# A change to a kernel

A Trainium2 kernel in raw Bass. Each change is traced through the code before it is run; then its result is given, and at the end why.

## The inputs

From the reference program:

~~~python
kernel_name = 'mk_lm_tower_d1_tok_ids768_r4_d7879d'
~~~

The reference program's inputs, by name, type and shape:

~~~text
x: int32 [8, 256]
L0_tok_emb_table: float32 [50257, 64]
L0_tok_spos0: float32 [3, 64]
L0_tok_spos1: float32 [3, 64]
L0_attn_gamma_in: float32 [192]
L0_attn_beta_in: float32 [192]
L0_attn_W_in: float32 [192, 768]
L0_attn_conv_w: float32 [384, 3]
L0_attn_conv_b: float32 [384]
L0_attn_x_proj_w: float32 [2, 384, 44]
L0_attn_dt_w: float32 [2, 12, 384]
L0_attn_dt_b: float32 [2, 384]
L0_attn_A_log: float32 [2, 384, 16]
L0_attn_D_skip: float32 [2, 384]
L0_attn_merge_w: float32 [2]
L0_attn_gamma_out: float32 [384]
L0_attn_beta_out: float32 [384]
L0_attn_W_out: float32 [384, 192]
L0_ffn_router_w: float32 [8, 192]
L0_ffn_probe_w: float32 [24, 192]
L0_ffn_router_emb: float32 [8, 24]
L0_ffn_fatigue: float32 [8]
L0_ffn_energy: float32 [8]
L0_ffn_w_fast1: float32 [8, 192, 768]
L0_ffn_w_slow1: float32 [8, 192, 768]
L0_ffn_h_fast1: float32 [8, 192, 768]
L0_ffn_m_gate1: float32 [8]
L0_ffn_b1: float32 [8, 768]
L0_ffn_w_fast2: float32 [8, 768, 192]
L0_ffn_w_slow2: float32 [8, 768, 192]
L0_ffn_h_fast2: float32 [8, 768, 192]
L0_ffn_m_gate2: float32 [8]
L0_ffn_b2: float32 [8, 192]
~~~

## The kernel

This version passes the check below. Parts that the changes do not touch are left out, as marked.

~~~python
import concourse.bass as bass
from concourse import mybir
from contextlib import ExitStack
FP32 = mybir.dt.float32
BF16 = mybir.dt.bfloat16
I32 = mybir.dt.int32
U32 = mybir.dt.uint32
ALU = mybir.AluOpType
ACT = mybir.ActivationFunctionType
AX = mybir.AxisListType
P = 128
BATCH, SEQ = 8, 256
TOK = BATCH * SEQ
TILES = TOK // P
SUB = 64
NPOS = 3
C = 192
KT, KC = 2, C // 2
DI = 384
DB = DI // P
NS = 16
RANK = 12
GT = 512
NG = TOK // GT
TG = GT // P
SG = GT // SEQ
# ... lines 27 to 33 stand in the diff
RC = E + DR + 1 + E
EPS = 1e-5
CH_CONV, CH_CB, CH_DTB, CH_ALOG, CH_D = 0, 3, 4, 6, 38
CH = 40
SHIFT = P.bit_length() - 1
# ... lines 39 to 43 left out
GATE_W = 2 * TG * DI
class Steps:
    def __init__(self, eng, sem, base=0):
        self.eng, self.sem, self.base, self.n = eng, sem, base, 0
    def __call__(self, ins):
        ins.then_inc(self.sem, 1)
# ... lines 50 to 52 left out
    def then(self, ins):
        self(ins)
        self.wait()
def build(nc, tok, emb, spos, pos, chan, w_in, gb_in, xproj, dt_w, gb_out, w_out, merge, w_route, emb_t,
          energy, fatigue, gates12, b1, b2, wf1, ws1, hf1, wf2, ws2, hf2, gates_dram, b_rows, x_rows, y_rows, out):
    ctx = ExitStack()
    with ctx:
        def sb(name, shape, dt=FP32):
            return ctx.enter_context(nc.sbuf_tensor(name, shape, dt))
        def sem(name):
            return ctx.enter_context(nc.semaphore(name))
        tok_sb = sb("tok_sb", [P, TILES], I32)
# ... lines 65 to 70 left out
        gb_in_sb = sb("gb_in_sb", [KC, KT, 2])
        merge_sb = sb("merge_sb", [P, 2])
        row_scale = sb("row_scale", [96, 1])
        w_route_sb = sb("w_route_sb", [KC, KT, RC])
# ... lines 75 to 78 left out
        b2_sb = sb("b2_sb", [E, C])
        eps_sb = sb("eps_sb", [P, 1])
        zeros = sb("zeros", [P, QN, SG])
# ... lines 82 to 86 left out
        before = sb("before", [P, P])
# ... lines 88 to 94 left out
        ln_in = sb("ln_in", [P, TILES, C])
        ln_flat = ln_in[:].rearrange("p a b -> p (a b)")
        resid = sb("resid", [P, TILES, C])
        stats = sb("stats", [P, TILES, 6])
        mv = sb("mv", [P, TILES, 2])
        rs = sb("rs", [P, TILES])
        mv2 = sb("mv2", [P, TILES, 2])
        rs2 = sb("rs2", [P, TILES])
        nt1 = sb("nt1", [P, TILES])
# ... lines 104 to 115 left out
        used = [0]
        def cut(shape, dt=FP32, parts=P):
            n = 1
            for s in shape:
                n *= s
            words = n if dt != BF16 else n // 2
            assert used[0] + words <= ARENA, used[0]
            v = arena[0:parts, used[0]:used[0] + words]
            used[0] += words
            if dt != FP32:
                v = v.bitcast(dt)
            if len(shape) == 2:
                v = v.rearrange("p (a b) -> p a b", b=shape[1])
            if len(shape) == 3:
                v = v.rearrange("p (a b c) -> p a b c", b=shape[1], c=shape[2])
            if len(shape) == 4:
                v = v.rearrange("p (a b c d) -> p a b c d", b=shape[1], c=shape[2], d=shape[3])
            return v
        u_all = [cut([DB, GT]) for _ in range(NG)]
        y_all = [m.rearrange("p a b -> p (a b)").rearrange("p (t d) -> p t d", d=DI) for m in u_all]
        temps = used[0]
        dt_all = [[cut([DB, GT]) for _ in range(2)] for _ in range(NG)]
        c_all = cut([NG, GT], BF16, parts=96)
        fronts = used[0]
        b_bc = [cut([QN, GT]) for _ in range(2)]
        decay = [cut([QN, GT]) for _ in range(DECAYS)]
        state = [cut([QN, GT]) for _ in range(STATES)]
        prod = [cut([QN, GT]) for _ in range(2)]
        dtu = [ln_flat[:, DB * GT * d:DB * GT * (d + 1)].rearrange("p (b t) -> p b t", b=DB) for d in range(2)]
        used[0] = temps
        conv = [cut([DB, GT]) for _ in range(2)]
        sz = [cut([TG, DI]) for _ in range(2)]
        gate_in = [cut([2, TG, DI]) for _ in range(2)]
        used[0] = fronts
        w_in_sb = cut([KT, 2 * DI], parts=KC)
        pos_sb = cut([2, C])
        spos_sb = cut([2, NPOS, SUB])
        w_probe = cut([C], parts=DR)
        w_x = cut([DB, P])
        dt_w_sb = cut([DI], parts=64)
        gb_out_sb = cut([2, DI])
        after_params = used[0]
        rows = cut([TILES, SUB])
        sel_d = cut([TILES, 2, NPOS])
        sel_e = cut([TILES, 2, NPOS])
        sel_w = cut([TILES, 2, NPOS])
# ... lines 162 to 176 stand in the diff
        HOT_B, HOT_A = TOP * TILES * P // 2, TOP * TILES * SLOTS
        hot_b = slot_flat[:, 0:HOT_B].bitcast(BF16).rearrange("p (a b) -> p a b", b=P)
        hot_a = slot_flat[:, HOT_B:HOT_B + HOT_A].bitcast(BF16).rearrange("p (a h b) -> p a h b", b=SLOTS, h=2)
        is_slot = slot_flat[:, HOT_B + HOT_A:HOT_B + 2 * HOT_A].rearrange("p (a b) -> p a b", b=SLOTS)
        w1_at = used[0]
        w1 = cut([E, KT, H], parts=KC + 1)
        w2_at = used[0]
        w2 = cut([E, HB, C])
        raw1 = [cut([KT, H], parts=KC) for _ in range(3)]
        raw2 = [cut([HB, C]) for _ in range(3)]
        slot_x_t = [cut([KT, P], parts=KC + 1) for _ in range(2)]
        x_cur = [cut([C]) for _ in range(2)]
        routed = cut([TILES, RC])
        w_out_sb = cut([DB, C])
        rt = {n: cut([TILES, E]) for n in ("a", "b", "logit", "top", "hot0", "hot1", "gate", "f")}
        rt_i = cut([TILES, E], U32)
        rt_sq = cut([TILES, DR])
        tables = used[0]
        rt_1 = {n: sb("rt1_" + n, [P, TILES]) for n in ("n2", "n", "m", "r", "tp", "d", "e", "s", "g0", "g1")}
        w2_flat = w2.rearrange("p a b c -> p (a b c)")
        def y_back(g):
            return w2_flat[:, TG * TOP * C * g:TG * TOP * C * (g + 1)].rearrange("p (t c) -> p t c", t=TG)
        LATE = E // 2
        used[0] = w1_at + LATE * KT * H
        gate_even, gate_odd = (cut([2, TG, DI]) for _ in range(2))
        assert used[0] <= w2_at
        used[0] = temps
        gate_back = [cut([2, TG, DI]), gate_odd, gate_even, gate_odd]
        used[0] = w2_at + LATE * HB * C
        y_t = [cut([DB, GT]) for _ in range(2)]
        x_g = [cut([TG, C]) for _ in range(2)]
        assert used[0] <= w2_at + E * HB * C
        x_g_t = [ln_flat[0:KC, KT * GT * i:KT * GT * (i + 1)].rearrange("p (k t) -> p k t", k=KT) for i in range(2)]
# ... lines 210 to 215 left out
        used[0] = tables
        B2_BANKS, B2_AT = (3, 4, 5, 6, 7, 0, 1, 2), P
        where_f, slot_f, place_f = (cut([TOP, TILES]) for _ in range(3))
        where_i, slot_i, place_i = (cut([TOP, TILES], I32) for _ in range(3))
        past = cut([SLOTS, E], parts=1)
        past_n = cut([SLOTS], parts=1)
        slot_expert = cut([SLOTS], I32, parts=1)
        cnt_i, cnt_s = (cut([E], I32) for _ in range(2))
        n_slots, end_slot, base_row = (cut([E]) for _ in range(3))
# ... lines 225 to 228 left out
        src_row = cut([SLOTS], I32)
        dst_row = cut([SLOTS], I32)
        ps = ctx.enter_context(nc.psum_tensor("ps", [P, 8, 512], FP32))
        Y, BCAST = 0, 3
        y_ps = ps[:, Y:Y + DB, :].rearrange("p a b -> p (a b)")
# ... lines 234 to 240 stand in the diff
        s_setup_v = sem("setup_vector")
        v_step = sem("vector_step")
        a_step = sem("scalar_step")
        p_step = sem("pool_step")
        s_sel_d = sem("select_logits_ready")
        s_sel_e = sem("select_exp_ready")
        s_sel_w = sem("select_weights_ready")
        s_cp = sem("row_copied")
        s_mix1 = sem("second_mix_ready")
        s_ln = sem("variance_ready")
        s_rstd = sem("rstd_ready")
        s_lnin = sem("ln_in_ready")
        s_res = sem("resid_ready")
        s_nega = sem("decay_rate_exp_ready")
        s_xn = sem("xn_ready")
        s_xn_ps = sem("xn_transposed")
        s_xn_t = sem("xn_t_ready")
        s_xi = sem("xi_ready")
        s_z = sem("z_ready")
        s_sz = sem("sz_ready")
        s_conv = sem("conv_ready")
        s_u = sem("u_ready")
# ... lines 263 to 343 left out
        FRONT_LOADS, PAR_LOADS = 2, 22
# ... lines 345 to 350 left out
        def _(sp):
            sp.dma_start(tok_sb[:], tok).then_inc(s_tok, 16)
            sp.dma_start(spos_sb.rearrange("p a b c -> p (a b c)"), spos.to_broadcast([P, 2 * NPOS * SUB])).then_inc(s_front, 16)
            sp.dma_start(pos_sb, pos).then_inc(s_front, 16)
            sp.wait_ge(s_setup_v, 1)
            loads = [(chan_sb[:], chan), (w_in_sb, w_in), (gb_in_sb[:], gb_in),
                     (dt_w_sb[0:RANK, :], dt_w[0]), (dt_w_sb[32:32 + RANK, :], dt_w[1]),
                     (merge_sb[:], merge.to_broadcast([P, 2])),
                     (gb_out_sb.rearrange("p a b -> p (a b)"), gb_out.to_broadcast([P, 2 * DI]))]
            for d in range(2):
                loads.append((row_scale[64 + NS * d:64 + NS * (d + 1), :], merge[:, d:d + 1].to_broadcast([NS, 1])))
                for at, first, n in ((32 * d, 0, RANK), (64 + NS * d, RANK, NS), (96 + NS * d, RANK + NS, NS)):
                    loads.append((w_x[:, :, at:at + n], xproj[:, d, :, first:first + n]))
            loads += [(w_route_sb[:, :, 0:E + DR], w_route), (emb_t_sb[:], emb_t[0:DR, 0:E]), (w_probe, emb_t[0:DR, E:E + C]),
                      (energy_sb[:], energy.to_broadcast([P, E])), (fatigue_sb[:], fatigue.to_broadcast([P, E])),
                      (mg_sb[:].rearrange("p a b -> p (a b)"), gates12.to_broadcast([P, 2 * E])),
                      (b2_sb[:], b2)]
            assert len(loads) == PAR_LOADS, len(loads)
            for dst, src in loads:
                sp.dma_start(dst, src).then_inc(s_par, 16)
# ... lines 371 to 383 left out
            def load_b(G, d):
                sp.dma_start(b_bc[d].rearrange("p n t -> p (n t)"),
                             b_rows[d, bass.ds(QN * G, QN), :].rearrange("(o n) t -> o (n t)", o=1).to_broadcast([P, QN * GT])).then_inc(s_b_ld[d], 16)
# ... lines 387 to 400 left out
            def load_first(e):
                for k, src in enumerate((wf1, ws1, hf1)):
                    sp.dma_start(raw1[k], src[bass.ds(e, 1), :, :, :].rearrange("e p a b -> (e p) a b")).then_inc(s_raw1, 16)
            def load_second(e):
                for k, src in enumerate((wf2, ws2, hf2)):
                    sp.dma_start(raw2[k], src[bass.ds(e, 1), :, :, :].rearrange("e p a b -> (e p) a b")).then_inc(s_raw2, 16)
# ... lines 407 to 415 left out
            for g in range(NG):
                sp.dma_start(y_back(g), y_rows[TOP * GT * g:TOP * GT * (g + 1), :].rearrange("(t p k) c -> p t (k c)", p=P, k=TOP)).then_inc(s_back[g], 16)
            for g in range(NG):
                sp.wait_ge(s_final, g + 1)
                sp.dma_start(out[GT * g:GT * (g + 1), :].rearrange("(t p) c -> p t c", p=P), resid[:, TG * g:TG * (g + 1), :]).then_inc(s_store, 16)
            sp.wait_ge(s_store, 16 * NG)
        @block.gpsimd
        def _(pool):
            g_ = nc.gpsimd
            st = Steps(pool, p_step)
# ... lines 426 to 432 stand in the diff
            g_.affine_select(out=ident[:], in_=ident[:], compare_op=ALU.not_equal, fill=1.0, base=0,
                             pattern=[[-1, P]], channel_multiplier=1).then_inc(s_ident, 1)
            for r in range(3):
                st.then(g_.affine_select(out=pick[:], in_=pick[:], compare_op=ALU.not_equal, fill=1.0, base=-32 * r,
                                         pattern=[[-1, 32]], channel_multiplier=1))
            st(g_.memset(before[:], 1.0))
            st(g_.iota(iota_i[:], pattern=[[1, E]], base=0, channel_multiplier=0))
            st(g_.iota(iota_pi[:], pattern=[[1, P]], base=0, channel_multiplier=0))
            st(g_.iota(row_ii[:], pattern=[[1, TOP], [TOP * P, TILES]], base=1, channel_multiplier=TOP))
            st(g_.iota(spare_i[:], pattern=[[P, SLOTS]], base=TOP * TOK + 1, channel_multiplier=1))
# ... lines 443 to 466 stand in the diff
                if g >= 2:
                    pool.wait_ge(s_gate_st[g % 2], 16)
                for i in range(2):
                    last = g_.tensor_tensor(gate_in[g % 2][:, i], sz[g % 2], gb_out_sb[:, i:i + 1, :].to_broadcast([P, TG, DI]), ALU.mult)
                last.then_inc(s_gate_in, 1)
            for n in range(2 * NG):
                pool.wait_ge(s_c, n + 1)
                g_.tensor_tensor(sp_pos[n % SP], sp_pos[n % SP], sp_w[n % SP], ALU.subtract).then_inc(s_rc, 1)
            pool.wait_ge(s_dt, 2 * NG)
            with pool.Fori(0, NG) as g:
                for q in range(NQ):
                    for k in range(PER_QUAD):
                        i = PER_QUAD * q + k
                        d, blk = divmod(k, DB)
# ... lines 481 to 484 left out
                        g_.tensor_tensor(state[i % STATES], dtu[d][:, blk:blk + 1, :].to_broadcast([P, QN, GT]),
                                         b_bc[d], ALU.mult).then_inc(s_in, 1)
            def combine(e):
                for raw, w, parts, row, loaded, made in ((raw1, w1, KC, 0, s_raw1, s_w1), (raw2, w2, P, 1, s_raw2, s_w2)):
                    f, s, h = (m.rearrange("p a b -> p (a b)") for m in raw)
                    n = w.shape[2] * w.shape[3]
                    flat = w.rearrange("p e a b -> p (e a b)")[0:parts]
                    pool.wait_ge(loaded, 48 * (e + 1))
                    st.then(g_.tensor_tensor(s, s, mg_sb[0:parts, row, e:e + 1].to_broadcast([parts, n]), ALU.mult))
                    st.then(g_.tensor_tensor(s, s, f, ALU.add))
                    g_.tensor_tensor(flat[:, n * e:n * (e + 1)], s, h, ALU.add).then_inc(made, 1)
            def gather(first, end):
                for s in range(first, end):
                    g_.indirect_dma_start(out=slot_rows[:, s, :], out_offset=None, in_=x_rows,
                                          in_offset=bass.IndirectOffsetOnAxis(ap=src_row[:, s:s + 1].bitcast(U32), axis=0)).then_inc(s_gather, 16)
# ... lines 500 to 512 left out
            for s in range(SLOTS):
                pool.wait_ge(s_y, s + 1)
                g_.indirect_dma_start(out=y_rows, out_offset=bass.IndirectOffsetOnAxis(ap=dst_row[:, s:s + 1].bitcast(U32), axis=0),
                                      in_=slot_rows[:, s, :], in_offset=None).then_inc(s_scatter, 16)
            pool.wait_ge(s_scatter, 16 * SLOTS)
        @block.vector
        def _(dve):
# ... lines 520 to 527 left out
            def moments(src, t0, n, m, done):
                for t in range(n):
                    st(v.bn_stats(stats[:, t0 + t, :], src(t)))
                st.wait()
                for t in range(n):
                    last = v.bn_aggr(m[:, t0 + t, :], stats[:, t0 + t, :])
                last.then_inc(done, 1)
            def newton(t0, n, m, root):
                var, r, a, b = m[:, t0:t0 + n, 1], root[:, t0:t0 + n], nt1[:, t0:t0 + n], nt2[:, t0:t0 + n]
                st.then(v.tensor_tensor(a, r, r, ALU.mult))
# ... lines 538 to 584 stand in the diff
                for t in range(TG):
                    i = g * TG + t
                    last = v.tensor_scalar(xn[g % 2][:, t, :], ln_in[:, i, :], rs2[:, i:i + 1], None, ALU.mult)
                last.then_inc(s_xn, 1)
            def constants():
# ... lines 590 to 597 left out
                st(v.tensor_copy(row_id[:], row_ii[:]))
                st(v.tensor_copy(spare[:], spare_i[:]))
                st.then(v.tensor_scalar(row_lo_i[:], row_ii[:], 63, None, ALU.bitwise_and))
                st.then(v.tensor_copy(row_lo[:], row_lo_i[:]))
                st(v.tensor_tensor(row_hi[:], row_id[:], row_lo[:], ALU.subtract))
# ... lines 603 to 620 stand in the diff
                    if g >= 2:
                        dve.wait_ge(s_u, DB * (g - 2) + blk + 1)
                    cv = conv[g % 2][:, blk, :].rearrange("p (s t) -> p s t", t=SEQ)
                    bank = ps[:, 2 + blk, :]
                    xi = bank.rearrange("p (s t) -> p s t", t=SEQ)
                    st.then(v.tensor_scalar(conv[g % 2][:, blk, :], bank, chan_sb[:, blk, 1:2], chan_sb[:, blk, CH_CB:CH_CB + 1],
                                            ALU.mult, ALU.add))
                    st.then(v.scalar_tensor_tensor(cv[:, :, 1:SEQ], xi[:, :, 0:SEQ - 1], chan_sb[:, blk, 0:1],
# ... lines 629 to 639 stand in the diff
            def split_c(g):
                hi, mid, lo = c_parts[g % 2]
                bank = ps[96:P, 0, :]
                dve.wait_ge(s_lb_ps, g + 1)
                if g >= 2:
                    dve.wait_ge(s_stack[g % 2], 48)
                st.then(v.tensor_copy(hi, bank))
                st.then(v.tensor_tensor(c_rest, bank, hi, ALU.subtract))
                st.then(v.tensor_copy(mid, c_rest))
                v.tensor_tensor(lo, c_rest, mid, ALU.subtract).then_inc(s_split, 1)
            def correction(n):
# ... lines 651 to 653 left out
                v.scalar_tensor_tensor(w, w, -1.0, e, ALU.add, ALU.subtract).then_inc(s_c, 1)
            def dt_sum(n):
                dt = dt_all[n // 2][n % 2]
                dve.wait_ge(s_l, n + 1)
                dve.wait_ge(s_rc, n + 1)
                v.tensor_tensor(dt, sp_pos[n % SP], dt, ALU.add).then_inc(s_dt, 1)
            def times_u(g, d):
                words = DB * GT
# ... lines 662 to 667 stand in the diff
                        dve.wait_ge(s_split, n // 2)
                    split_c(n // 2)
                correction(n)
# ... lines 671 to 677 stand in the diff
                    times_u(0, 1)
            dve.sem_inc(s_mul, MUL0)
            dve.sem_inc(s_scan, PER_QUAD)
            dt_sum(2 * NG - 1)
            dve.wait_ge(s_dt, 2 * NG)
# ... lines 683 to 716 left out
            def gate_y(g):
                dve.wait_ge(s_gate_ld[g], 16)
                for t in range(TG):
                    i = TG * g + t
                    st(v.scalar_tensor_tensor(y_all[g][:, t, :], y_all[g][:, t, :], mv[:, i, 0:1], gate_back[g][:, 0, t, :],
                                              ALU.subtract, ALU.mult))
                st.wait()
                for t in range(TG):
                    i = TG * g + t
                    last = v.scalar_tensor_tensor(y_all[g][:, t, :], y_all[g][:, t, :], rs[:, i:i + 1], gate_back[g][:, 1, t, :],
                                                  ALU.mult, ALU.add)
                last.then_inc(s_yn, 1)
            def add_layer(g):
                dve.wait_ge(s_o_ps, g + 1)
                part = resid[:, TG * g:TG * (g + 1), :]
                v.tensor_tensor(part.rearrange("p (a b) c -> p a (b c)", b=2), part.rearrange("p (a b) c -> p a (b c)", b=2),
                                ps[:, 3:5, 0:2 * C], ALU.add).then_inc(s_added, 1)
                dve.wait_ge(s_added, g + 1)
                moments(lambda t: resid[:, TG * g + t, :], TG * g, TG, mv2, s_ln2)
            def norm_x(g):
                dve.wait_ge(s_rstd2, g + 1)
                newton(TG * g, TG, mv2, rs2)
# ... lines 739 to 741 left out
                for t in range(TG):
                    i = TG * g + t
                    last = v.tensor_scalar(x_g[g % 2][:, t, :], resid[:, i, :], mv2[:, i, 0:1], rs2[:, i:i + 1], ALU.subtract, ALU.mult)
# ... lines 745 to 748 left out
            v.tensor_copy(w_route_sb[:, :, E + DR + 1:RC], ps[0:KC, 7, E:(1 + KT) * E].rearrange("p (k e) -> p k e", k=KT)).then_inc(s_wr, 1)
            dve.wait_ge(s_rstd_y, 1)
            newton(0, TG * (NG - 1), mv, rs)
            gate_y(0)
            dve.wait_ge(s_yv, NG)
            moments(lambda t: y_all[NG - 1][:, t, :], TG * (NG - 1), TG, mv, s_ln_y)
            for g in range(NG):
                if g + 1 == NG - 1:
                    dve.wait_ge(s_rstd_y, 2)
                    newton(TG * (NG - 1), TG, mv, rs)
# ... lines 759 to 766 left out
            st(v.tensor_reduce(rt_1["n2"][:], rt_sq, AX.X, ALU.add))
# ... lines 768 to 773 left out
            st(v.reciprocal(rt_1["r"][:], rt_1["m"][:]))
            st(v.reciprocal(gain_1[:], gain_r[:]))
            st(v.tensor_scalar(rt_1["tp"][:], routed[:, :, E + DR], 0.02 / C, None, ALU.mult))
            st(v.tensor_scalar(gain_p[:], gain[:], 1.0, None, ALU.add))
            st(v.tensor_tensor(bias_e[:], energy_sb[:], fatigue_sb[:], ALU.subtract))
            st.wait()
            def by_tile(m):
                return m[:].unsqueeze(2).to_broadcast([P, TILES, E])
# ... lines 782 to 796 left out
            v.tensor_tensor(rt_1["d"][:], rt["top"][:, :, 1], rt["top"][:, :, 0], ALU.subtract).then_inc(s_gd, 1)
            st.wait()
            st.then(v.tensor_copy(rt["f"], rt_i))
            st(v.tensor_tensor(rt["hot0"], by_expert(iota_e), rt["f"][:, :, 0:1].to_broadcast([P, TILES, E]), ALU.is_equal))
            st(v.tensor_tensor(rt["hot1"], by_expert(iota_e), rt["f"][:, :, 1:2].to_broadcast([P, TILES, E]), ALU.is_equal))
# ... lines 802 to 805 left out
            st.then(v.reciprocal(rt_1["g0"][:], rt_1["s"][:]))
# ... lines 807 to 816 left out
            st.then(v.tensor_scalar(cnt_i, run_tot[:, :, TILES - 1], float(P - 1), None, ALU.add))
# ... lines 818 to 820 left out
            st(v.tensor_tensor(past, iota_p[0:1, 0:SLOTS].unsqueeze(2).to_broadcast([1, SLOTS, E]),
                               end_slot[0:1, :].unsqueeze(1).to_broadcast([1, SLOTS, E]), ALU.is_ge))
            st.then(v.tensor_tensor(base_row, end_slot, n_slots, ALU.subtract))
            st(v.tensor_scalar(base_row, base_row, float(P), None, ALU.mult))
            st.then(v.tensor_tensor(offs, run_tot, tot, ALU.subtract))
            st.then(v.tensor_tensor(offs, offs, base_row.unsqueeze(2).to_broadcast([P, E, TILES]), ALU.add))
# ... lines 827 to 832 left out
            for k in range(TOP):
                st(v.tensor_reduce(where_f[:, k, :], picked[k], AX.X, ALU.add))
            st.then(v.tensor_reduce(past_n, past, AX.X, ALU.add))
            st(v.tensor_scalar(slot_expert, past_n, float(E - 1), None, ALU.min))
# ... lines 837 to 841 left out
            def each(m, n):
                return m.rearrange("p k t -> p (k t)").unsqueeze(2).to_broadcast([P, TOP * TILES, n])
            st.then(v.tensor_tensor(is_slot, iota_p[:, 0:SLOTS].unsqueeze(1).to_broadcast([P, TOP * TILES, SLOTS]), each(slot_f, SLOTS), ALU.is_equal))
            for h, part in enumerate((row_hi, row_lo)):
                st(v.tensor_tensor(hot_a[:, :, h, :], is_slot, each(part[:], SLOTS), ALU.mult))
            v.tensor_tensor(hot_b, iota_p[:].unsqueeze(1).to_broadcast([P, TOP * TILES, P]), each(place_f, P), ALU.is_equal).then_inc(s_place, 1)
# ... lines 848 to 857 left out
            for i in range(2):
                last = v.memset(slot_x_t[i][KC:KC + 1, KT - 1, :], 1.0)
            last.then_inc(s_one, 1)
            for first, bank, n in ((5, 0, 3), (0, 3, 5)):
                part = resid[:, 2 * first:2 * (first + n), :].rearrange("p (a b) c -> p a (b c)", b=2)
                last = v.tensor_tensor(part, part, ps[:, bank:bank + n, B2_AT:B2_AT + 2 * C], ALU.add)
# ... lines 864 to 868 left out
            def keep(s):
                dve.wait_ge(s_o2, s + 1)
                row = slot_rows[:, bass.ds(s, 1), :].rearrange("p a c -> p (a c)") if not isinstance(s, int) else slot_rows[:, s, :]
                v.tensor_copy(row, ps[:, 3, 0:C]).then_inc(s_y, 1)
# ... lines 873 to 878 left out
            for g in range(NG):
# ... lines 880 to 882 left out
                for k in range(TOP):
                    for t in range(TG):
                        i = g * TG + t
                        last = v.scalar_tensor_tensor(resid[:, i, :], y_back(g)[:, t, C * k:C * k + C], rt_1[f"g{k}"][:, i:i + 1],
                                                      resid[:, i, :], ALU.mult, ALU.add)
# ... lines 888 to 893 left out
        def _(act):
            a = nc.scalar
            a.preload_act_table_set("natural_log_exp_and_others")
            st = Steps(act, a_step)
            def rstd(t0, n, m, root, ready, k, done):
                act.wait_ge(ready, k)
# ... lines 900 to 940 stand in the diff
                    act.wait_ge(s_b_st[g % 2], 32)
                a.activation(lb[g % 2], ps[0:96, 0, :], ACT.Copy, scale=row_scale[:]).then_inc(s_lb, 1)
            a.preload_act_table_set("natural_log_exp_and_others")
            keep_lb(0)
            for g in range(NG):
                for d in range(2):
# ... lines 947 to 949 left out
                    if n == 0:
                        act.wait_ge(s_u, NG * DB)
# ... lines 952 to 957 left out
                    for blk in range(DB):
                        act.wait_ge(s_dt_ps, DB * n + blk + 1)
                        bias = chan_sb[:, blk, CH_DTB + d:CH_DTB + d + 1]
                        bank = ps[:, DT_BANK + DB * d + blk, :]
                        st(a.activation(dt[:, blk, :], bank, ACT.Abs, bias=bias))
                        a.activation(sp_pos[n % SP][:, blk, :], bank, ACT.Relu, bias=bias).then_inc(s_pos, 1)
                    st.wait()
                    a.activation(sp_e[n % SP], dt, ACT.Exp, scale=-1.0).then_inc(s_e, 1)
# ... lines 966 to 968 left out
                    a.activation(dt, sp_e[n % SP], ACT.Ln, bias=1.0).then_inc(s_l, 1)
            def exps(k, g, G):
                d, blk = divmod(k, DB)
# ... lines 972 to 975 left out
                for n in range(QN):
                    q = G - NQ * g
                    scale = neg_a[:, blk, d, bass.ds(q * QN + n, 1)]
                    a.activation(out_b[:, n, :, lo:hi], src[:, :, lo:hi], ACT.Exp, scale=scale)
                a.activation(out_b[:, :, :, 0 if d == 0 else SEQ - 1], zeros[:], ACT.Copy).then_inc(s_decay, 1)
            def keep_y(g):
                act.wait_ge(s_sum, SUM0 + NQ * PER_QUAD * (g + 1))
                for t in range(TG):
                    last = a.activation(y_all[g][:, t, :], y_ps[:, DI * t:DI * (t + 1)], ACT.Copy, accum_out=y_sum[:, TG * g + t:TG * g + t + 1])
                last.then_inc(s_yv, 1)
            def moments_y(g):
                tiles = slice(TG * g, TG * (g + 1))
                act.wait_ge(s_yv, g + 1)
                st(a.activation(mv[:, tiles, 0], y_sum[:, tiles], ACT.Copy, scale=1.0 / DI))
                st.then(a.activation(y_neg[:, tiles], y_sum[:, tiles], ACT.Copy, scale=-1.0 / DI))
                for t in range(TG):
                    i = TG * g + t
                    st(a.activation(ps[:, 7, P:P + DI], y_all[g][:, t, :], ACT.Square, bias=y_neg[:, i:i + 1], accum_out=y_sq[:, i:i + 1]))
                    st.wait()
                a.activation(mv[:, tiles, 1], y_sq[:, tiles], ACT.Copy, scale=1.0 / DI).then_inc(s_ln_y, 1)
# ... lines 996 to 999 left out
            for g in range(NG):
# ... lines 1001 to 1006 left out
                if g == NG - 1:
                    rstd(0, TG * g, mv, rs, s_ln_y, g, s_rstd_y)
# ... lines 1009 to 1018 left out
            rstd(TG * (NG - 1), TG, mv, rs, s_ln_y, NG, s_rstd_y)
            def keep_y_t(g):
# ... lines 1021 to 1023 left out
                a.activation(y_t[g % 2], ps[:, 0:DB, :], ACT.Copy).then_inc(s_yt, 1)
# ... lines 1025 to 1027 left out
            def route(g):
                act.wait_ge(s_xg, g + 1)
                act.dma_start(x_rows[GT * g:GT * (g + 1), :].rearrange("(t p) c -> p t c", p=P), x_g[g % 2]).then_inc(s_xs[g % 2], 16)
# ... lines 1031 to 1033 left out
                a.activation(x_g_t[g % 2], ps[0:KC, 5:5 + KT, :], ACT.Copy).then_inc(s_xg_t, 1)
            def keep_routed(g):
                act.wait_ge(s_r_ps, g + 1)
                a.activation(routed[:, TG * g:TG * (g + 1), :],
                             ps[:, 7, :].rearrange("p (t c) -> p t c", t=TG)[:, :, 0:RC], ACT.Copy).then_inc(s_r, 1)
            keep_y_t(0)
            for g in range(NG):
# ... lines 1041 to 1044 left out
                rstd(TG * g, TG, mv2, rs2, s_ln2, g + 1, s_rstd2)
# ... lines 1046 to 1054 left out
            act.dma_start(w1[KC:KC + 1, :, 1, :], b1).then_inc(s_bias, 16)
# ... lines 1056 to 1060 left out
            a.activation(rt_1["e"][:], rt_1["d"][:], ACT.Exp).then_inc(s_ge, 1)
            for part in range(4):
                act.wait_ge(s_gt_ps, part + 1)
                a.activation(gate_t[:, GT * part:GT * (part + 1)], ps[0:E, 3 + part, :], ACT.Copy).then_inc(s_gt, 1)
            def copy_x(s, half):
# ... lines 1066 to 1068 left out
                a.activation(x_cur[half], slot_rows[:, bass.ds(s, 1), :].rearrange("p a c -> p (a c)"), ACT.Copy).then_inc(s_xc, 1)
            def keep_x_t(s, half):
# ... lines 1071 to 1073 left out
                a.activation(slot_x_t[half][0:KC], ps[0:KC, 2, 0:KT * P].rearrange("p (k t) -> p k t", t=P), ACT.Copy).then_inc(s_xt, 1)
# ... lines 1075 to 1095 left out
        def _(pe):
            t_ = nc.tensor
            mm = t_.matmul
            def transpose(o, src, parts, start=True):
                return mm(o, src, ident[0:parts, 0:parts], start=start, stop=True, is_transpose=True, skip_group_check=True)
            pe.wait_ge(s_ident, 1)
            pe.wait_ge(s_par, 16 * (PAR_LOADS))
            def norm_transposes(g):
                pe.wait_ge(s_xn, g + 1)
                for t in range(TG):
# ... lines 1106 to 1130 stand in the diff
                    pe.wait_ge(s_lb, g)
                    pe.wait_ge(s_split, g)
                for blk in range(DB):
                    last = mm(ps[:, 0, :], w_x[:, blk, :], u_all[g][:, blk, :], start=blk == 0, stop=blk == DB - 1)
                last.then_inc(s_lb_ps, 1)
            projections(0)
            pe.wait_ge(s_conv, NG * DB)
            pe.wait_ge(s_sz, NG * TG)
            for g in range(NG):
                pe.wait_ge(s_lb, g + 1)
                for d in range(2):
                    for blk in range(DB):
                        if g:
                            pe.wait_ge(s_pos, DB * (2 * (g - 1) + d) + blk + 1)
                        mm(ps[:, DT_BANK + DB * d + blk, :], dt_w_sb[32 * d:32 * d + RANK, P * blk:P * blk + P],
# ... lines 1146 to 1148 left out
            def c_rows(g, G, d):
                pe.wait_ge(s_mul, DB * (2 * G + d) + MUL0)
                for n in range(QN):
                    j = (G - NQ * g) * QN + n + NS * d
                    last = mm(ps[:, BCAST + n, :], pick[:, bass.ds(j, 1)].to_broadcast([96, P]), c_all[:, g, :], start=True, stop=True)
# ... lines 1154 to 1163 left out
            def skip_term(g, tiles):
                for t in tiles:
                    for blk in range(DB):
                        c = t * DB + blk
                        mm(y_ps[:, P * c:P * c + P], u_all[g][:, blk, P * t:P * t + P], skip[:, blk, :], start=False, stop=True,
# ... lines 1169 to 1188 left out
            mm(ps[:, 7, 0:E], ones[0:DR, :], emb_sq[:], start=True, stop=True)
            for k in range(KT):
                last = mm(ps[0:KC, 7, (1 + k) * E:(2 + k) * E], w_probe[:, KC * k:KC * k + KC], emb_t_sb[:], start=True, stop=True)
# ... lines 1192 to 1210 left out
            def out_product(g):
# ... lines 1212 to 1214 left out
                for t in range(TG):
                    for blk in range(DB):
                        last = mm(ps[:, 3 + t // 2, C * (t % 2):C * (t % 2) + C], y_t[g % 2][:, blk, P * t:P * t + P], w_out_sb[:, blk, :],
                                  start=blk == 0, stop=blk == DB - 1)
                last.then_inc(s_o_ps, 1)
            def route(g):
# ... lines 1221 to 1223 left out
                for t in range(TG):
                    for k in range(KT):
                        last = transpose(ps[0:KC, 5 + k, P * t:P * t + P], x_g[g % 2][:, t, KC * k:KC * k + KC], P)
# ... lines 1227 to 1230 left out
                for t in range(TG):
                    for k in range(KT):
                        last = mm(ps[:, 7, P * t:P * t + RC], x_g_t[g % 2][:, k, P * t:P * t + P], w_route_sb[:, k, :],
# ... lines 1234 to 1246 left out
            mm(ps[:, 1, 0:TILES * E], ones[:], hot_cols, start=True, stop=True).then_inc(s_cnt, 1)
# ... lines 1248 to 1374 left out
~~~

## The check

Each version is built for the chip and then run in the instruction-level simulator with its race detector on. The run must end, and the outputs must be finite and agree with the reference within bounds. A version can fail by a data race, a semaphore race, a deadlock, NaN or inf, wrong values, a read of memory that it has not written, or a refusal by the build. The simulator fills memory that was never written with NaN and refuses most reads of bytes that still belong to an earlier tile.

## Change 1, to the kernel above

~~~diff
--- before.py
+++ after.py
@@ -27,7 +27,6 @@
 NQ, QN = 4, 4
 E, H = 8, 768
 HB = H // P
-HT = TILES // 2
 STATES, DECAYS = 4, 3
 SP = 3
 DR = 24
@@ -162,15 +161,15 @@
         sel_m = cut([TILES, 2])
         sel_s = cut([TILES, 2])
         sel_r = cut([TILES, 2])
-        mix = [cut([HT, SUB]) for _ in range(2)]
+        mix = [cut([TG, SUB]) for _ in range(2)]
         used[0] = after_params
         lb = [cut([GT], parts=96) for _ in range(2)]
         c_rest = cut([GT])[96:P]
         c_parts = [[cut([GT], BF16)[96:P] for _ in range(3)] for _ in range(2)]
         sp_pos, sp_e, sp_w = zip(*[[cut([DB, GT]) for _ in range(3)] for _ in range(SP)])
-        used[0] -= 3 * DB * GT
+        used[0] -= 2 * TG * C + NG * KT * GT
         xn = [cut([TG, C]) for _ in range(2)]
-        xn_t = [cut([KT, GT], parts=KC) for _ in range(2)]
+        xn_t = [cut([KT, GT], parts=KC) for _ in range(NG)]
         used[0] = 0
         slot_rows = cut([SLOTS, C])
         slot_flat = slot_rows.rearrange("p a b -> p (a b)")
@@ -234,7 +233,7 @@
         s_tok = sem("tokens_loaded")
         s_front = sem("front_loaded")
         s_par = sem("params_loaded")
-        s_rows = [sem("rows_gathered_0"), sem("rows_gathered_1")]
+        s_rows = [sem(f"rows_gathered_{i}") for i in range(NG)]
         s_ln_in = sem("layer_norm_variance_ready")
         s_rstd_in = sem("layer_norm_rstd_ready")
         s_ident = sem("ident_ready")
@@ -426,7 +425,7 @@
             pool.wait_ge(s_tok, 16)
             for t in range(TILES):
                 g_.indirect_dma_start(out=rows[:, t, :], out_offset=None, in_=emb,
-                                      in_offset=bass.IndirectOffsetOnAxis(ap=tok_sb[:, t:t + 1].bitcast(U32), axis=0)).then_inc(s_rows[t // HT], 16)
+                                      in_offset=bass.IndirectOffsetOnAxis(ap=tok_sb[:, t:t + 1].bitcast(U32), axis=0)).then_inc(s_rows[t // TG], 16)
             st(g_.memset(ident[:], 0.0))
             st(g_.memset(pick[:], 0.0))
             st.wait()
@@ -443,24 +442,26 @@
             st.wait()
             g_.affine_select(out=before[:], in_=before[:], compare_op=ALU.is_ge, fill=0.0, base=-1,
                              pattern=[[1, P]], channel_multiplier=-1).then_inc(s_ident, 1)
-            pool.wait_ge(s_sel_w, 2)
             pool.wait_ge(s_front, 16 * FRONT_LOADS)
-            half = slice(HT, TILES)
-            dst = ln_in[:, half, 2 * SUB:3 * SUB]
-            for k in range(NPOS):
-                o = dst if k == 0 else mix[1]
-                st.then(g_.tensor_tensor(o, spos_sb[:, 1:2, k, :].to_broadcast([P, HT, SUB]),
-                                         sel_w[:, half, 1, k:k + 1].to_broadcast([P, HT, SUB]), ALU.mult))
-                if k:
-                    ins = g_.tensor_tensor(dst, dst, mix[1], ALU.add)
-                    if k == NPOS - 1:
-                        ins.then_inc(s_mix1, 1)
-                    else:
-                        st.then(ins)
-            for h in range(2):
-                half = slice(HT * h, HT * (h + 1))
-                pool.wait_ge(s_lnin, h + 1)
-                g_.tensor_tensor(resid[:, half, :], resid[:, half, :], ln_in[:, half, :], ALU.add).then_inc(s_res, 1)
+            for g in range(1, NG):
+                pool.wait_ge(s_sel_w, g + 1)
+                part = slice(TG * g, TG * (g + 1))
+                dst = ln_in[:, part, 2 * SUB:3 * SUB]
+                for k in range(NPOS):
+                    o = dst if k == 0 else mix[1]
+                    st.then(g_.tensor_tensor(o, spos_sb[:, 1:2, k, :].to_broadcast([P, TG, SUB]),
+                                             sel_w[:, part, 1, k:k + 1].to_broadcast([P, TG, SUB]), ALU.mult))
+                    if k:
+                        ins = g_.tensor_tensor(dst, dst, mix[1], ALU.add)
+                        if k == NPOS - 1:
+                            ins.then_inc(s_mix1, 1)
+                            pool.wait_ge(s_mix1, g)
+                        else:
+                            st.then(ins)
+            for g in range(NG):
+                part = slice(TG * g, TG * (g + 1))
+                pool.wait_ge(s_lnin, g + 1)
+                g_.tensor_tensor(resid[:, part, :], resid[:, part, :], ln_in[:, part, :], ALU.add).then_inc(s_res, 1)
             pool.wait_ge(s_par, 16 * PAR_LOADS)
             for g in range(NG):
                 pool.wait_ge(s_sz, TG * (g + 1))
@@ -538,47 +539,47 @@
                 st.then(v.scalar_tensor_tensor(b, var, EPS, a, ALU.add, ALU.mult))
                 st.then(v.tensor_scalar(a, b, -0.5, 1.5, ALU.mult, ALU.add))
                 st.then(v.tensor_tensor(r, r, a, ALU.mult))
-            def select(h):
-                half = slice(HT * h, HT * (h + 1))
-                dve.wait_ge(s_rows[h], 16 * HT)
-                six = rows[:, half, 0:2 * NPOS].rearrange("p t (i k) -> p t i k", k=NPOS)
-                st.then(v.tensor_reduce(sel_m[:, half], six, AX.X, ALU.max))
-                v.tensor_tensor(sel_d[:, half], six, sel_m[:, half].unsqueeze(3).to_broadcast([P, HT, 2, NPOS]), ALU.subtract).then_inc(s_sel_d, 1)
-                dve.wait_ge(s_sel_e, h + 1)
-                st.then(v.tensor_reduce(sel_s[:, half], sel_e[:, half], AX.X, ALU.add))
-                st.then(v.reciprocal(sel_r[:, half], sel_s[:, half]))
-                v.tensor_tensor(sel_w[:, half], sel_e[:, half], sel_r[:, half].unsqueeze(3).to_broadcast([P, HT, 2, NPOS]), ALU.mult).then_inc(s_sel_w, 1)
-                dve.wait_ge(s_sel_w, h + 1)
+            def select(g):
+                part = slice(TG * g, TG * (g + 1))
+                dve.wait_ge(s_rows[g], 16 * TG)
+                six = rows[:, part, 0:2 * NPOS].rearrange("p t (i k) -> p t i k", k=NPOS)
+                st.then(v.tensor_reduce(sel_m[:, part], six, AX.X, ALU.max))
+                v.tensor_tensor(sel_d[:, part], six, sel_m[:, part].unsqueeze(3).to_broadcast([P, TG, 2, NPOS]), ALU.subtract).then_inc(s_sel_d, 1)
+                dve.wait_ge(s_sel_e, g + 1)
+                st.then(v.tensor_reduce(sel_s[:, part], sel_e[:, part], AX.X, ALU.add))
+                st.then(v.reciprocal(sel_r[:, part], sel_s[:, part]))
+                v.tensor_tensor(sel_w[:, part], sel_e[:, part], sel_r[:, part].unsqueeze(3).to_broadcast([P, TG, 2, NPOS]), ALU.mult).then_inc(s_sel_w, 1)
+                dve.wait_ge(s_sel_w, g + 1)
                 dve.wait_ge(s_front, 16 * FRONT_LOADS)
-            def mix_in(h, i):
-                half = slice(HT * h, HT * (h + 1))
-                dst = ln_in[:, half, SUB * (i + 1):SUB * (i + 2)]
+            def mix_in(g, i):
+                part = slice(TG * g, TG * (g + 1))
+                dst = ln_in[:, part, SUB * (i + 1):SUB * (i + 2)]
                 for k in range(NPOS):
                     o = dst if k == 0 else mix[0]
-                    st.then(v.tensor_tensor(o, spos_sb[:, i:i + 1, k, :].to_broadcast([P, HT, SUB]),
-                                            sel_w[:, half, i, k:k + 1].to_broadcast([P, HT, SUB]), ALU.mult))
+                    st.then(v.tensor_tensor(o, spos_sb[:, i:i + 1, k, :].to_broadcast([P, TG, SUB]),
+                                            sel_w[:, part, i, k:k + 1].to_broadcast([P, TG, SUB]), ALU.mult))
                     if k:
                         st.then(v.tensor_tensor(dst, dst, mix[0], ALU.add))
-            def embed(h):
-                half = slice(HT * h, HT * (h + 1))
-                dve.wait_ge(s_cp, h + 1)
+            def embed(g):
+                part = slice(TG * g, TG * (g + 1))
+                dve.wait_ge(s_cp, g + 1)
                 st.then(v.scalar_tensor_tensor(
-                    resid[:, half, :].rearrange("p (b t) c -> p b (t c)", t=2), ln_in[:, half, :].rearrange("p (b t) c -> p b (t c)", t=2),
-                    float(C) ** 0.5, pos_sb.rearrange("p t c -> p (t c)").unsqueeze(1).to_broadcast([P, BATCH // 2, 2 * C]),
+                    resid[:, part, :].rearrange("p (b t) c -> p b (t c)", t=2), ln_in[:, part, :].rearrange("p (b t) c -> p b (t c)", t=2),
+                    float(C) ** 0.5, pos_sb.rearrange("p t c -> p (t c)").unsqueeze(1).to_broadcast([P, SG, 2 * C]),
                     ALU.mult, ALU.add))
-                moments(lambda t: resid[:, HT * h + t, :], HT * h, HT, mv, s_ln)
-            def norm_twice(h):
-                half = slice(HT * h, HT * (h + 1))
-                dve.wait_ge(s_rstd, h + 1)
-                newton(HT * h, HT, mv, rs)
-                st.then(v.tensor_tensor(nt1[:, half], rs[:, half], rs[:, half], ALU.mult))
-                v.tensor_tensor(mv2[:, half, 1], mv[:, half, 1], nt1[:, half], ALU.mult).then_inc(s_ln_in, 1)
-                for t in range(HT * h, HT * (h + 1)):
+                moments(lambda t: resid[:, TG * g + t, :], TG * g, TG, mv, s_ln)
+            def norm_twice(g):
+                part = slice(TG * g, TG * (g + 1))
+                dve.wait_ge(s_rstd, g + 1)
+                newton(TG * g, TG, mv, rs)
+                st.then(v.tensor_tensor(nt1[:, part], rs[:, part], rs[:, part], ALU.mult))
+                v.tensor_tensor(mv2[:, part, 1], mv[:, part, 1], nt1[:, part], ALU.mult).then_inc(s_ln_in, 1)
+                for t in range(TG * g, TG * (g + 1)):
                     last = v.tensor_scalar(ln_in[:, t, :], resid[:, t, :], mv[:, t, 0:1], rs[:, t:t + 1], ALU.subtract, ALU.mult)
                 last.then_inc(s_lnin, 1)
-                dve.wait_ge(s_lnin, h + 1)
-                dve.wait_ge(s_rstd_in, h + 1)
-                newton(HT * h, HT, mv2, rs2)
+                dve.wait_ge(s_lnin, g + 1)
+                dve.wait_ge(s_rstd_in, g + 1)
+                newton(TG * g, TG, mv2, rs2)
             def norm_in(g):
                 if g >= 2:
                     dve.wait_ge(s_xn_ps, g - 1)
@@ -603,18 +604,16 @@
                 for blk in range(DB):
                     last = v.tensor_scalar(skip[:, blk, :], ident[:], d_merged[:, blk:blk + 1], None, ALU.mult)
                 last.then_inc(s_skip, 1)
-            select(0)
-            mix_in(0, 0)
-            mix_in(0, 1)
-            embed(0)
-            norm_twice(0)
-            norm_in(0)
-            norm_in(1)
-            select(1)
-            mix_in(1, 0)
-            dve.wait_ge(s_mix1, 1)
-            embed(1)
-            dve.wait_ge(s_par, 16 * PAR_LOADS)
+            def begin(g):
+                select(g)
+                mix_in(g, 0)
+                if g == 0:
+                    mix_in(g, 1)
+                else:
+                    dve.wait_ge(s_mix1, g)
+                embed(g)
+                norm_twice(g)
+                norm_in(g)
             def convolve(g):
                 for blk in range(DB):
                     dve.wait_ge(s_xi, DB * g + blk + 1)
@@ -629,11 +628,13 @@
                                                    cv[:, :, 1:SEQ], ALU.mult, ALU.add))
                     v.scalar_tensor_tensor(cv[:, :, 0:SEQ - 1], xi[:, :, 1:SEQ], chan_sb[:, blk, 2:3],
                                            cv[:, :, 0:SEQ - 1], ALU.mult, ALU.add).then_inc(s_conv, 1)
-            norm_twice(1)
+            begin(0)
+            begin(1)
+            begin(2)
+            dve.wait_ge(s_par, 16 * PAR_LOADS)
             convolve(0)
-            norm_in(2)
+            begin(3)
             convolve(1)
-            norm_in(3)
             constants()
             convolve(2)
             convolve(3)
@@ -662,6 +663,7 @@
                 dt = arena[:, bass.ds(g * (2 * words) + (temps + d * words), words)]
                 u = arena[:, bass.ds(g * words, words)]
                 v.tensor_tensor(dtu[d].rearrange("p b t -> p (b t)"), dt, u, ALU.mult).then_inc(s_x, 1)
+            dve.wait_ge(s_xn_ps, NG)
             for n in range(2 * NG):
                 if n % 2 == 0:
                     if n:
@@ -671,7 +673,7 @@
                 if n:
                     dt_sum(n - 1)
                 if n == 4:
-                    dve.wait_ge(s_res, 2)
+                    dve.wait_ge(s_res, NG)
                     dve.wait_ge(s_xn_ps, NG)
                     dve.wait_ge(s_dt, n)
                     times_u(0, 0)
@@ -900,41 +902,52 @@
                 st.then(a.activation(nt2[:, t0:t0 + n], m[:, t0:t0 + n, 1], ACT.Ln, bias=eps_sb[:]))
                 a.activation(root[:, t0:t0 + n], nt2[:, t0:t0 + n], ACT.Exp, scale=-0.5).then_inc(done, 1)
             act.wait_ge(s_setup_v, 1)
-            def select_exp(h):
-                half = slice(HT * h, HT * (h + 1))
-                act.wait_ge(s_sel_d, h + 1)
-                a.activation(sel_e[:, half], sel_d[:, half], ACT.Exp).then_inc(s_sel_e, 1)
-                a.activation(ln_in[:, half, 0:SUB], rows[:, half], ACT.Copy).then_inc(s_cp, 1)
-            def norm_roots(h):
-                rstd(HT * h, HT, mv, rs, s_ln, h + 1, s_rstd)
-                rstd(HT * h, HT, mv2, rs2, s_ln_in, h + 1, s_rstd_in)
+            def select_exp(g):
+                part = slice(TG * g, TG * (g + 1))
+                act.wait_ge(s_sel_d, g + 1)
+                a.activation(sel_e[:, part], sel_d[:, part], ACT.Exp).then_inc(s_sel_e, 1)
+                a.activation(ln_in[:, part, 0:SUB], rows[:, part], ACT.Copy).then_inc(s_cp, 1)
+            def norm_roots(g):
+                rstd(TG * g, TG, mv, rs, s_ln, g + 1, s_rstd)
+                rstd(TG * g, TG, mv2, rs2, s_ln_in, g + 1, s_rstd_in)
+            def keep_xn_t(g):
+                act.wait_ge(s_xn_ps, g + 1)
+                for k in range(KT):
+                    a.activation(xn_t[g][:, k, :], ps[0:KC, k, :], ACT.Identity, scale=gb_in_sb[:, k, 0:1],
+                                 bias=gb_in_sb[:, k, 1:2]).then_inc(s_xn_t, 1)
             select_exp(0)
             norm_roots(0)
-            act.wait_ge(s_par, 16 * (PAR_LOADS))
+            select_exp(1)
+            act.wait_ge(s_par, 16 * PAR_LOADS)
+            keep_xn_t(0)
+            norm_roots(1)
+            select_exp(2)
+            keep_xn_t(1)
+            norm_roots(2)
+            select_exp(3)
+            norm_roots(3)
             a.activation(neg_a[:], chan_sb[:, :, CH_ALOG:CH_ALOG + 2 * NS].rearrange("p b (d n) -> p b d n", n=NS), ACT.Exp).then_inc(s_nega, 1)
-            def keep_xn_t(g):
-                act.wait_ge(s_xn_ps, g + 1)
-                if g >= 2:
-                    act.wait_ge(s_z, TG * (g - 1))
-                for k in range(KT):
-                    a.activation(xn_t[g % 2][:, k, :], ps[0:KC, k, :], ACT.Identity, scale=gb_in_sb[:, k, 0:1],
-                                 bias=gb_in_sb[:, k, 1:2]).then_inc(s_xn_t, 1)
-            select_exp(1)
-            keep_xn_t(0)
-            keep_xn_t(1)
-            norm_roots(1)
-            for g in range(NG):
-                if 0 < g < NG - 1:
-                    keep_xn_t(g + 1)
+            keep_xn_t(2)
+            def silu_u(g):
+                for blk in range(DB):
+                    act.wait_ge(s_conv, DB * g + blk + 1)
+                    a.activation(u_all[g][:, blk, :], conv[g % 2][:, blk, :], ACT.Silu).then_inc(s_u, 1)
+            def silu_z(g):
                 if g >= 2:
                     act.wait_ge(s_gate_in, g - 1)
                 for t in range(TG):
                     n = TG * g + t
                     act.wait_ge(s_z, n + 1)
                     a.activation(sz[g % 2][:, t, :], ps[:, 5 + n % 3, 0:DI], ACT.Silu).then_inc(s_sz, 1)
-                for blk in range(DB):
-                    act.wait_ge(s_conv, DB * g + blk + 1)
-                    a.activation(u_all[g][:, blk, :], conv[g % 2][:, blk, :], ACT.Silu).then_inc(s_u, 1)
+            silu_u(0)
+            keep_xn_t(3)
+            silu_u(1)
+            silu_u(2)
+            silu_z(0)
+            silu_u(3)
+            silu_z(1)
+            silu_z(2)
+            silu_z(3)
             def keep_lb(g):
                 act.wait_ge(s_lb_ps, g + 1)
                 if g >= 2:
@@ -1106,25 +1119,22 @@
                     for k in range(KT):
                         last = transpose(ps[0:KC, k, P * t:P * t + P], xn[g % 2][:, t, KC * k:KC * k + KC], P)
                 last.then_inc(s_xn_ps, 1)
-            norm_transposes(0)
-            for g in range(NG):
-                x = xn_t[g % 2]
+            for g in range(NG):
+                norm_transposes(g)
                 pe.wait_ge(s_xn_t, KT * (g + 1))
                 for blk in range(DB):
                     if g:
                         pe.wait_ge(s_conv, DB * (g - 1) + blk + 1)
                     for k in range(KT):
-                        last = mm(ps[:, 2 + blk, :], w_in_sb[:, k, P * blk:P * blk + P], x[:, k, :], start=k == 0, stop=k == KT - 1)
+                        last = mm(ps[:, 2 + blk, :], w_in_sb[:, k, P * blk:P * blk + P], xn_t[g][:, k, :], start=k == 0, stop=k == KT - 1)
                     last.then_inc(s_xi, 1)
-                if g + 1 < NG:
-                    norm_transposes(g + 1)
-                for t in range(TG):
-                    n = TG * g + t
-                    if n >= 3:
-                        pe.wait_ge(s_sz, n - 2)
-                    for k in range(KT):
-                        last = mm(ps[:, 5 + n % 3, 0:DI], x[:, k, P * t:P * t + P], w_in_sb[:, k, DI:2 * DI], start=k == 0, stop=k == KT - 1)
-                    last.then_inc(s_z, 1)
+            for n in range(TILES):
+                g, t = divmod(n, TG)
+                if n >= 3:
+                    pe.wait_ge(s_sz, n - 2)
+                for k in range(KT):
+                    last = mm(ps[:, 5 + n % 3, 0:DI], xn_t[g][:, k, P * t:P * t + P], w_in_sb[:, k, DI:2 * DI], start=k == 0, stop=k == KT - 1)
+                last.then_inc(s_z, 1)
             def projections(g):
                 pe.wait_ge(s_u, DB * (g + 1))
                 if g:
~~~

### Trace

1. Hunks in diff order.
- `HT` is removed. `mix` shrinks to `[TG, SUB]`.
- The rewind before `xn` becomes `2 * TG * C + NG * KT * GT`, and `xn_t` has NG buffers.
- `s_rows` has four semaphores, and gathers signal `t // TG`.
- Pool mixes groups 1..3 separately and adds resid four times (`s_mix1`, `s_res`).
- DVE `select`, `mix_in`, `embed` and `norm_twice` go per group. `begin(g)` chains them.
- DVE gains `wait_ge(s_xn_ps, NG)` before the n loop, and the `s_res` wait becomes NG.
- ACT is reordered; `keep_xn_t` drops its `s_z` wait; `silu_u` and `silu_z` are split.
- PE does transposes and xi products for every group, then all z products.

2. Arena, with offsets from `after_params`, in words. `lb` is 0..1024, `c_rest` 1024..1536, `c_parts` 1536..3072. The sp sets follow: 9 × 1536 = 13824, ending at 16896. The rewind is 2·4·192 + 4·2·512 = 1536 + 4096 = 5632, so `xn` starts at 11264 and `xn_t[3]` ends at 16896 exactly. Peak space does not grow. Set 2 starts at 3072 + 9216 = 12288, so the new `xn` reaches 1024 words back into `sp_w[1]` (10752..12288). Previously it lay in set 2 only.

3. Can `sp_w[1]` be written at n = 1 while PE still transposes `xn`? DVE now runs `dve.wait_ge(s_xn_ps, NG)` before the loop, and PE increments that after the last transpose of each group. MATMULs complete in program order by the Trainium skill's TensorE page, so four counts mean every read of `xn` is over. The writing line of `correction` is left out, but `w` is its in-place operand and its last instruction is on DVE. An ACT write of it would also be safe, because ACT waits `s_xn_ps` 4 in `keep_xn_t(3)`.

4. `sp_pos[2]` (12288..13824) covers the tail of `xn[1]` and `xn_t[0]`; `sp_e[2]` and `sp_w[2]` cover `xn_t[1..3]`. ACT writes `sp_pos[2]` at n = 2, after `silu_z(3)` waited `s_z` 16, so every z product, the last reader of `xn_t`, has finished. DVE's `sp_w[2]` at n = 2 comes after `dt_sum(1)`, which needs `s_l` 2 from ACT, beyond that same point. The overlay holds.

5. The early buffers: `rows` 0..1024, `sel_d/e/w` 1024..1312, `sel_m/s/r` to 1408, `mix` 1408..1920. They overlay `lb`, `c_rest` and `c_parts`. `lb[0]` is written by ACT after it saw `s_sel_d` 4, which follows DVE's last read of `rows`. Pool reads `sel_w` and `mix[1]` until `s_mix1` 3; DVE waits for that in `begin(3)`, well before `split_c(0)`. Nothing collides.

6. Pool mixing, g = 1, 2, 3: `s_sel_w` ≥ 2, 3, 4. Within a group each product and add is waited on. Is `mix[1]` rewritten while the previous final add reads it? `pool.wait_ge(s_mix1, g)` follows each final add, so no. Group 0 is done by DVE with `mix[0]`. The final resid loop waits `s_lnin` 1..4; DVE reads resid in `norm_twice(g)` before that count, and the Pool read and DVE's later `norm_in` read of `ln_in` may overlap harmlessly. `ln_in` is first overwritten through `dtu` at n == 4, behind `s_res` NG and `s_xn_ps` NG.

7. Shapes. TG = 4 and SG = 2: `embed` rearranges 4 tiles into b = 2, t = 2, and pos broadcasts to `[P, SG, 2 * C]`, which matches. `six` is [P,4,2,3], reduced to `sel_m` [P,4,2]. Each `s_rows[g]` gets 4 × 16 = 64 and is awaited at `16 * TG`, the full count for its own gathers, as the DMA page asks.

8. Deadlock, start. DVE `begin(0)` sends `s_sel_d` 1; ACT `select_exp(0)` answers with `s_sel_e` and `s_cp` 1; moments give `s_ln` 1, `norm_roots(0)` gives `s_rstd` 1, DVE gives `s_ln_in` 1, ACT `s_rstd_in` 1, and `norm_in(0)` gives `s_xn` 1. ACT `select_exp(1)` then serves `begin(1)`. ACT next waits `s_par` and `s_xn_ps` 1; PE needs only `s_ident`, `s_par` and `s_xn` 1. So `keep_xn_t(0)` runs, then `norm_roots(1)` frees `begin(1)`.

9. Middle. `select_exp(2)` comes before `keep_xn_t(1)`. PE at g = 1 transposes after `s_xn_t` 2 and `s_xn` 2, giving `s_xn_ps` 2, then blocks on `s_conv` 1. DVE needs `norm_roots(2)` to finish `begin(2)`; ACT reaches it without `s_conv`. `norm_in(2)` waits `s_xn_ps` 1, already met. `convolve(0)` then raises `s_conv` to 3, and PE issues xi for group 1 and transposes group 2 on `s_xn` 3.

10. End. DVE `begin(3)` uses `select_exp(3)` and `norm_roots(3)`, which ACT issues before `keep_xn_t(2)`. `norm_in(3)` waits `s_xn_ps` 2. `convolve(1)` gives `s_conv` 6, so PE goes through group 2 and transposes group 3; ACT `silu_u(0)` needs `s_conv` 3, and `keep_xn_t(3)` needs `s_xn_ps` 4, reachable. `convolve(2)` waits `s_u` 1..3, `convolve(3)` waits 4..6 from `silu_u(1)`. PE's fourth xi needs `s_conv` 7..9, then z starts; `silu_u(2)` precedes `silu_z(0)` and needs no z. `silu_u(3)` needs `s_conv` 10..12, which needs no z either. There is no cycle.

11. z: n = 3 waits `s_sz` 1, n = 15 waits 13. `silu_z(2)` waits `s_gate_in` 1, which Pool gives after `s_sz` 4 and its resid loop. Pool at g = 2 waits `s_gate_st[0]`; the store's lines are left out. `constants` is only partly printed: `s_nega` is posted before `keep_xn_t(2)`, and that ACT position depends on nothing after `begin(3)`, so such a wait would be met.

12. PSUM. Banks 0 and 1 are rewritten by transposes of group g + 1 only after PE passed `s_xn_t` KT·(g+1), so ACT has read both. Banks 2..4 wait for each block's `s_conv`, whose instruction is the last reader. Banks 5..7 rotate under `s_sz`. `projections(0)` reuses bank 0 after `s_xn_t` 8.

13. Remaining reuse. `xn[0]` and `xn[1]` are guarded in `norm_in` by `s_xn_ps` g − 1. `conv[g % 2]` is guarded by `s_u`, `sz` by `s_gate_in`. ACT's second `rstd` rewrites `nt2` only after `s_ln_in`, and DVE's `newton` on that slice precedes that increment. `gb_in_sb` is read after `s_par`; `pos_sb` after `s_front`. Any further use of `HT` would sit in unprinted lines; none printed remains.

14. No fault was met. The riskiest new access is `sp_w[1]` over `xn`, closed by the added `dve.wait_ge(s_xn_ps, NG)`; next is `sp_pos[2]` over `xn_t[0]`, closed by `act.wait_ge(s_z, n + 1)` at n = 15. The forecast is that the version passes, with residual doubt over unprinted lines.

Verdict before the run: it passes the check (chance of passing: 88 in 100).

### Result

The version passed the check.

## Why change 1 passed

A near version deadlocked:

~~~text
DeadlockException: Deadlock detected!
simulate(): machine quiescent with 63 timeline(s) still parked — deadlock:
  core 0 I-2225: parked on SemWait { wait: SyncWait { sync_type: semaphore, id: 114, ant_name: Some("select_logits_ready"), wait_mode: sem_ge_imm, wait_value: Some(1), wait_reg: None }, receive_overhead_ns: 8 }
  core 0 I-293: parked on SemWait { wait: SyncWait { sync_type: semaphore, id: 116, ant_name: Some("select_weights_ready"), wait_mode: sem_ge_imm, wait_value: Some(2), wait_reg: None }, receive_overhead_ns: 35 }
[cut]
~~~

From that version to this one:

~~~diff
--- before.py
+++ after.py
@@ -629,5 +629,4 @@
                     v.scalar_tensor_tensor(cv[:, :, 0:SEQ - 1], xi[:, :, 1:SEQ], chan_sb[:, blk, 2:3],
                                            cv[:, :, 0:SEQ - 1], ALU.mult, ALU.add).then_inc(s_conv, 1)
-            norm_twice(1)
             begin(0)
             begin(1)
~~~

The new order could most easily break at the start of the DVE queue. `begin(g)` now holds the whole per-group chain, and `norm_twice(g)` opens with `dve.wait_ge(s_rstd, g + 1)`. That count comes only from ACT's `norm_roots(g)`, after `s_ln` from `embed(g)`, so `norm_twice` must follow its own `select` and `embed`. The old `norm_twice(1)` stood after `convolve`'s definition, behind `embed(1)`. This version deletes it, so the first call there is `begin(0)`, which starts with `select(0)`.

The near version differs only by keeping `norm_twice(1)` before `begin(0)`. By the code, DVE would then wait for `s_rstd` 2 before issuing any `select`. The message agrees: one instruction is parked on `select_logits_ready` at 1, which fits ACT's `select_exp(0)`, and another on `select_weights_ready` at 2, which fits Pool's first mixing trip. Both counts come from `select` on DVE. The DVE entry is cut from the message, so its park on `s_rstd` is read from the code, not from the message.

In the passing version ACT's order `select_exp(0)`, `norm_roots(0)`, `select_exp(1)`, `keep_xn_t(0)`, `norm_roots(1)` meets DVE's order without a cycle. The deciding rule, that a queue blocked on a count made only behind its own wait never moves, follows from the code.

On a chip. No chip run of this version is shown, and a pass in the simulator leaves that open.

The trace in hindsight. Steps 8 to 10 decided it: they walk DVE, ACT and PE from `begin(0)` onward and find no cycle. They never remark that `norm_twice(1)` is deleted, which is the line the near version shows to matter.

One step is false. Step 4: "DVE's `sp_w[2]` at n = 2 comes after `dt_sum(1)`, which needs `s_l` 2". In the loop `correction(n)` stands before `dt_sum(n - 1)`, so only `dt_sum(0)`, needing `s_l` 1, precedes `correction(2)`. The overlay still holds, since ACT posts `s_l` 1 after `silu_z(3)`.

Step 3 (the first write of `sp_w[1]`) and step 11 (`constants`, the gate stores) rested on left-out lines. The pass settles those doubts for the simulated run only.

To carry over. When straight-line calls on one engine are folded into a per-group function, check that every old call is removed or still follows the work that feeds its first wait. A leftover consumer at the head of the queue stalls the very engine that must start the chain.
